# A change to a kernel

A Trainium2 kernel in Tile. Each change is traced through the code before it is run; then its result is given, and at the end why.

## The inputs

The reference program's inputs, by name, type and shape:

~~~text
x: float32 [16, 512, 512]
ctx_768: float32 [16, 120, 384]
g_xattn: float32 [1]
g_ffn: float32 [1]
L0_xattn_Wq: float32 [512, 512]
L0_xattn_bq: float32 [512]
L0_xattn_Wk: float32 [384, 512]
L0_xattn_bk: float32 [512]
L0_xattn_Wv: float32 [384, 512]
L0_xattn_bv: float32 [512]
L0_xattn_Wo: float32 [512, 512]
L0_xattn_bo: float32 [512]
L0_ffn_weight_q: int8 [512, 512]
L0_ffn_weight_scale: float32 [512]
L0_ffn_bias: float32 [512]
~~~

## The kernel

This version passes the check below.

~~~python
from contextlib import ExitStack
import concourse.bass as bass
import concourse.tile as tile
from concourse import mybir, bass_isa
from concourse.masks import make_identity
from concourse._compat import with_exitstack
FP = mybir.dt.float32
HP = mybir.dt.float16
I8 = mybir.dt.int8
I32 = mybir.dt.int32
AF = mybir.ActivationFunctionType
ALU = mybir.AluOpType
AX = mybir.AxisListType
PSUM = bass.MemoryType.PSUM
B, S, D, DC, KV = 16, 512, 512, 384, 120
NS = S // 128
NJ = 4
NG = 4
CQ = D // 128
CK = DC // 128
MAGIC = 12582912.0
PERIOD = 43.0
PBUFS = 4
XBUFS = 4
QSBUFS = 4
MSH = 2.0 ** -15
EXPMASK = 0x7F800000
@with_exitstack
def flamingo(ctx, tc, x, y, g_x, g_f, Wq, bq, Wk, bk, Wv, bv, Wo, bo, w8, wsc, fb, out):
    nc = tc.nc
    act, dve, pool, pe, sp = nc.scalar, nc.vector, nc.gpsimd, nc.tensor, nc.sync
    cp = ctx.enter_context(tc.tile_pool(name="const", bufs=1))
    xp = ctx.enter_context(tc.tile_pool(name="xp", bufs=XBUFS))
    fp = ctx.enter_context(tc.tile_pool(name="fp", bufs=2))
    ffp = ctx.enter_context(tc.tile_pool(name="ffp", bufs=4))
    hp = ctx.enter_context(tc.tile_pool(name="hp", bufs=1))
    qsp = ctx.enter_context(tc.tile_pool(name="qsp", bufs=QSBUFS))
    pp = ctx.enter_context(tc.tile_pool(name="pp", bufs=PBUFS))
    op = ctx.enter_context(tc.tile_pool(name="op", bufs=4))
    sm = ctx.enter_context(tc.tile_pool(name="sm", bufs=3))
    ps_s = ctx.enter_context(tc.tile_pool(name="ps_s", bufs=2, space=PSUM))
    ps_o = ctx.enter_context(tc.tile_pool(name="ps_o", bufs=1, space=PSUM))
    ps_g = ctx.enter_context(tc.tile_pool(name="ps_g", bufs=2, space=PSUM))
    x_v = x.rearrange("b (p s) d -> b p s d", s=NS)
    o_v = out.rearrange("b (p s) d -> b p s d", s=NS)
    xt = {}
    plan = []
    base = [0.0]
    def at(t, f, *args):
        plan.append((base[0] + t, len(plan), f, args))
    bias3 = cp.tile([128, 3, NJ], FP)
    gates = cp.tile([128, 2], FP)
    tg = cp.tile([128, 2], FP)
    mhalf = cp.tile([128, NS], FP)
    magic = cp.tile([128, 1], FP)
    ident = cp.tile([128, 128], HP)
    sel = cp.tile([KV, NG, 32], FP)
    ks = [cp.tile([97, NG, NJ, KV], HP, name=f"ks{i}") for i in range(2)]
    kd = cp.tile([128, NJ, NG, KV], HP)
    yhl = cp.tile([128, 2, DC], HP)
    part = cp.tile([128, 16], FP)
    stat = cp.tile([128, 8], FP)
    sall = cp.tile([128, 8], FP)
    p_q = cp.tile([128, 1], FP)
    s_q = cp.tile([128, 1], FP)
    bq4 = cp.tile([128, NJ], FP)
    pv = cp.tile([128, 6], FP)
    iv = cp.tile([128, 6], FP)
    s8 = cp.tile([128, 4], FP)
    ay = cp.tile([128, 1], FP)
    py64 = cp.tile([128, 1], FP)
    s_k = cp.tile([128, 1], FP)
    c_k = cp.tile([128, 1], FP)
    c_v = cp.tile([128, 1], FP)
    bks = cp.tile([128, NJ], FP)
    s_o = cp.tile([128, 1], FP)
    c_o = cp.tile([128, 1], FP)
    e_s = cp.tile([128, 1], FP)
    w_q = cp.tile([128, 2, CQ, D], HP)
    w_k = cp.tile([128, 2, CK, D], HP)
    w_v = cp.tile([128, 2, CK, D], HP)
    w_o = cp.tile([128, 2, CQ, D], HP)
    w_f = cp.tile([128, CQ * CQ, 128], HP)
    w_fv = w_f.rearrange("p (o i) n -> p i o n", i=CQ)
    bvb = cp.tile([KV, D], FP)
    bob = cp.tile([128, D], FP)
    wsb = cp.tile([128, D], FP)
    fbb = cp.tile([128, D], FP)
    s_y = s8[:, 3:4]
    def load_x(b):
        xt[b] = xp.tile([128, NS, D], FP, tag="x", name=f"x{b}")
        sp.dma_start(out=xt[b], in_=x_v[b])
    def amax(dst, src, ax):
        dve.tensor_reduce(dst, src, ax, ALU.max, apply_absolute_value=True)
    def pow2(dst, src):
        dve.tensor_scalar(dst, src, 1e-12, None, ALU.max)
        dve.tensor_single_scalar(dst.bitcast(I32), dst.bitcast(I32), EXPMASK, ALU.bitwise_and)
    def plan_S():
        wf = {}
        y_f = y.rearrange("b k d -> (b k d)").rearrange("(p f) -> p f", p=128)
        NYF = B * KV * DC // 128 // 6
        src = {"q": Wq, "k": Wk, "v": Wv}
        dst = {"q": w_q, "k": w_k, "v": w_v, "o": w_o}
        nch = {"q": CQ, "k": CK, "v": CK, "o": CQ}
        scl = {"q": s_q, "k": s8[:, 0:1], "v": s8[:, 1:2], "o": s8[:, 2:3]}
        rows = {"bv": (bvb, bv), "bo": (bob, bo), "ws": (wsb, wsc), "fb": (fbb, fb)}
        col = {"q": 0, "k": 2, "v": 4, "o": 6}
        def consts():
            pool.memset(mhalf, -0.5)
            pool.memset(magic, MAGIC)
            make_identity(nc, ident)
            pool.memset(sel, 0.0)
            for g in range(NG):
                pool.memset(sel[:, g].rearrange("p (a b) -> p a b", b=NG)[:, :, g : g + 1], 1.0)
            pool.memset(yhl, 0.0)
            pool.memset(kd, 0.0)
        def krow(i):
            pool.memset(ks[i][96:97], -(2.0 ** 15))
        def ld(w, i):
            n = min(2, nch[w] - 2 * i)
            if w == "o":
                wf[w, i] = hp.tile([128, 2, D], FP, tag=("oh", "ol")[i], name=f"wf{w}{i}")
                for j in range(NJ):
                    act.dma_start(
                        out=wf[w, i][32 * j : 32 * j + 32],
                        in_=Wo[128 * j + 64 * i : 128 * j + 64 * i + 64, :].rearrange("(g d) n -> d g n", d=32),
                    )
            else:
                wf[w, i] = pp.tile([128, 2, D], FP, tag="P", name=f"wf{w}{i}")
                act.dma_start(
                    out=wf[w, i][:, 0:n, :],
                    in_=src[w][256 * i : 256 * i + 128 * n, :].rearrange("(c p) n -> p c n", p=128),
                )
        def mx(w, i):
            n = min(2, nch[w] - 2 * i)
            amax(part[:, col[w] + i : col[w] + i + 1], wf[w, i][:, 0:n, :], AX.XY)
        def hi(w, i):
            n = min(2, nch[w] - 2 * i)
            act.activation(dst[w][:, 0, 2 * i : 2 * i + n, :], wf[w, i][:, 0:n, :], AF.Copy, scale=scl[w])
        def lo(w, i):
            n = min(2, nch[w] - 2 * i)
            dve.scalar_tensor_tensor(
                dst[w][:, 1, 2 * i : 2 * i + n, :], wf[w, i][:, 0:n, :], scl[w],
                dst[w][:, 0, 2 * i : 2 * i + n, :], ALU.mult, ALU.subtract,
            )
        def ldb():
            for i, v in enumerate((bq, bk, bv)):
                act.dma_start(out=bias3[:, i, :], in_=v.rearrange("(j p) -> p j", p=128))
        def ldg():
            act.dma_start(out=gates[:, 0:1], in_=g_x.partition_broadcast(128))
            act.dma_start(out=gates[:, 1:2], in_=g_f.partition_broadcast(128))
        def ldrow(w):
            d, v = rows[w]
            act.dma_start(out=d, in_=v.partition_broadcast(d.shape[0]))
        def gate():
            act.activation(tg, gates, AF.Tanh)
        def statq():
            amax(stat[:, 1:2], bias3[:, 0, :], AX.X)
            dve.tensor_tensor(stat[:, 0:1], part[:, 0:1], part[:, 1:2], ALU.max)
        def allq():
            pool.partition_all_reduce(sall[:, 0:2], stat[:, 0:2], 128, bass_isa.ReduceOp.max)
        def scaleq():
            dve.scalar_tensor_tensor(p_q, sall[:, 1:2], 1.0 / 512, sall[:, 0:1], ALU.mult, ALU.add)
            pow2(p_q, p_q)
            dve.reciprocal(s_q, p_q)
            dve.tensor_scalar(s_q, s_q, 8.0, None, ALU.mult)
            dve.tensor_scalar(bq4, bias3[:, 0, :], s_q, 4.0, ALU.mult, ALU.mult)
        def ldy(i):
            wf["y", i] = qsp.tile([128, NYF], FP, tag="qs", name=f"ys{i}")
            sp.dma_start(out=wf["y", i], in_=y_f[:, i * NYF : (i + 1) * NYF])
        def mxy(i):
            amax(part[:, 10 + i : 11 + i], wf["y", i], AX.X)
        def stats():
            amax(stat[:, 3:4], bias3[:, 1, :], AX.X)
            amax(stat[:, 5:6], bias3[:, 2, :], AX.X)
            for w in "kvo":
                c = col[w]
                dve.tensor_tensor(stat[:, c : c + 1], part[:, c : c + 1], part[:, c + 1 : c + 2], ALU.max)
            amax(stat[:, 7:8], part[:, 10:16], AX.X)
        def alls():
            pool.partition_all_reduce(sall[:, 2:8], stat[:, 2:8], 128, bass_isa.ReduceOp.max)
        def scales():
            dve.tensor_scalar(ay, sall[:, 7:8], float(DC), None, ALU.mult)
            dve.tensor_copy(pv[:, 0:1], sall[:, 2:3])
            dve.tensor_copy(pv[:, 1:2], sall[:, 4:5])
            dve.tensor_copy(pv[:, 2:4], sall[:, 6:8])
            dve.scalar_tensor_tensor(pv[:, 4:5], sall[:, 2:3], ay, sall[:, 3:4], ALU.mult, ALU.add)
            dve.scalar_tensor_tensor(pv[:, 5:6], sall[:, 4:5], ay, sall[:, 5:6], ALU.mult, ALU.add)
            pow2(pv, pv)
            dve.reciprocal(iv, pv)
            dve.tensor_scalar(s8, iv[:, 0:4], 8.0, None, ALU.mult)
            dve.tensor_scalar(py64, pv[:, 3:4], 1.0 / 64, None, ALU.mult)
            dve.tensor_scalar(s_k, iv[:, 4:5], 2.0 ** 9, None, ALU.mult)
            dve.scalar_tensor_tensor(c_k, pv[:, 0:1], py64, s_k, ALU.mult, ALU.mult)
            dve.tensor_scalar(bks, bias3[:, 1, :], s_k, None, ALU.mult)
        def scales2():
            dve.tensor_tensor(c_v, pv[:, 1:2], py64, ALU.mult)
            dve.tensor_scalar(s_o, iv[:, 5:6], 2.0 ** 13, None, ALU.mult)
            dve.scalar_tensor_tensor(
                e_s, pv[:, 4:5], (32.0 ** -0.5) / (32.0 * 512.0), p_q, ALU.mult, ALU.mult
            )
            dve.scalar_tensor_tensor(c_o, pv[:, 5:6], 2.0 ** -16, pv[:, 2:3], ALU.mult, ALU.mult)
            dve.tensor_tensor(c_o, c_o, tg[:, 0:1], ALU.mult)
        def gated(w, i):
            act.activation(rows[w][0], rows[w][0], AF.Copy, scale=tg[:, i : i + 1])
        def ldf():
            wf["f"] = pp.tile([128, CQ * D // 4], I32, tag="P", name="w8t")
            act.dma_start(
                out=wf["f"].rearrange("p (c n) -> p c n", c=CQ), in_=w8.rearrange("(c p) n -> p c n", p=128)
            )
        def castf():
            wf["h"] = pp.tile([128, CQ * D], HP, tag="P", name="w8h")
            act.activation(wf["h"], wf["f"].bitcast(I8), AF.Copy)
        def trf():
            sp.dma_start_transpose(w_f, wf["h"])
        t = -86
        at(t, load_x, 0)
        at(t, ld, "q", 0)
        at(t + 0.7, ld, "q", 1)
        at(t + 0.7, consts)
        at(t + 1.3, ldb)
        at(t + 3, ldg)
        at(t + 4, gate)
        for i in range(6):
            at(t + 1 + 1.7 * i, ldy, i)
            at(t + 11 + 1.7 * i, mxy, i)
        for i in range(2):
            at(t + 4.5 + i, ld, "k", i)
            at(t + 7.5 + i, mx, "q", i)
            at(t + 14.1 + i, hi, "q", i)
            at(t + 15.2 + i, lo, "q", i)
            at(t + 17.5 + 1.2 * i, mx, "k", i)
            at(t + 16.5 + i, ld, "v", i)
            at(t + 21.4 + 1.2 * i, mx, "v", i)
            at(t + 17.7 + i, ld, "o", i)
            at(t + 23.5 + 1.2 * i, mx, "o", i)
            at(t + 30 + i, hi, "k", i)
            at(t + 30.8 + i, lo, "k", i)
            at(t + 34 + i, hi, "v", i)
            at(t + 34.8 + i, lo, "v", i)
            at(t + 40 + i, hi, "o", i)
            at(t + 40.8 + i, lo, "o", i)
            at(t + 6 + 2 * i, krow, i)
        at(t + 10, statq)
        at(t + 10.5, allq)
        at(t + 12, scaleq)
        at(t + 25.5, stats)
        at(t + 26.5, alls)
        at(t + 27.5, scales)
        at(t + 31.5, scales2)
        at(t + 20, ldrow, "bv")
        at(t + 20.7, ldrow, "bo")
        at(t + 21.4, ldrow, "ws")
        at(t + 22, ldrow, "fb")
        at(t + 36, gated, "bo", 0)
        at(t + 37, gated, "ws", 1)
        at(t + 38, gated, "fb", 1)
        at(t + 35, ldf)
        at(t + 42, castf)
        at(t + 50, trf)
    def rstd_of(mv, tagp, n):
        ve = sm.tile([128, n], FP, tag=tagp + "ve", name="ve")
        pool.tensor_scalar(ve, mv[:, :, 1], 1e-5, None, ALU.add)
        r0 = sm.tile([128, n], FP, tag=tagp + "r0", name="r0")
        pool.tensor_tensor(r0, ve, mhalf[:, 0:n], ALU.pow)
        t = sm.tile([128, n], FP, tag=tagp + "t", name="t")
        pool.tensor_tensor(t, r0, r0, ALU.mult)
        pool.tensor_tensor(t, t, ve, ALU.mult)
        pool.tensor_scalar(t, t, -0.5, 1.5, ALU.mult, ALU.add)
        return r0, t
    xT, V, QS, qhl, OT = {}, {}, {}, {}, {}
    def plan_A(b):
        box = {}
        def stats(s):
            if box.get("st") is None:
                box["st"] = sm.tile([128, NS, 6], FP, tag="st1", name="st1")
                box["mv"] = sm.tile([128, NS, 2], FP, tag="mv1", name="mv1")
            dve.bn_stats(box["st"][:, s, :], xt[b][:, s, :])
            dve.bn_aggr(box["mv"][:, s, :], box["st"][:, s, :])
        def scal1():
            box["rt"] = rstd_of(box["mv"], "a", NS)
        def scal2():
            box["r4"] = sm.tile([128, NS], FP, tag="r4", name="r4")
            dve.scalar_tensor_tensor(box["r4"], box["rt"][0], 4.0, box["rt"][1], ALU.mult, ALU.mult)
            box["m4"] = sm.tile([128, NS], FP, tag="m4", name="m4")
            dve.scalar_tensor_tensor(box["m4"], box["mv"][:, :, 0], -1.0, box["r4"], ALU.mult, ALU.mult)
        def norm(s):
            box["xf", s] = ffp.tile([128, D], FP, tag="f", name="xf")
            act.activation(
                box["xf", s], xt[b][:, s, :], AF.Identity,
                bias=box["m4"][:, s : s + 1], scale=box["r4"][:, s : s + 1],
            )
        def high(s):
            if box.get("xh") is None:
                box["xh"] = hp.tile([128, NS, D], HP, tag="xh", name="xh")
            act.activation(box["xh"][:, s, :], box["xf", s], AF.Copy)
        def low(s):
            if box.get("xl") is None:
                box["xl"] = hp.tile([128, NS, D], HP, tag="xl", name="xl")
            pool.tensor_tensor(box["xl"][:, s, :], box["xf", s], box["xh"][:, s, :], ALU.subtract)
        def addb():
            pool.dma_start(out=xt[b], in_=bob.unsqueeze(1).to_broadcast([128, NS, D]), accum_op=ALU.add)
        def tr(i):
            t = hp.tile([128, NS * CQ, 128], HP, tag=f"xT{i}", name=f"xT{i}")
            sp.dma_start_transpose(t, box[("xh", "xl")[i]].rearrange("p s d -> p (s d)"))
            xT[b, i] = t.rearrange("d (s c) p -> d c s p", c=CQ)
        if b:
            at(-60, load_x, b)
        for s in range(NS):
            at(-40 + 0.7 * s, stats, s)
        at(-37, scal1)
        at(-35.6, scal2)
        for s in range(NS):
            at(-35.4 + 1.6 * s, norm, s)
            at(-34.9 + 1.6 * s, high, s)
            at(-34.3 + 1.6 * s, low, s)
        at(-9, addb)
        at(-28.9, tr, 0)
        at(-27.2, tr, 1)
    def plan_K(b):
        i = b % 2
        box = {}
        def ld():
            box["y"] = hp.tile([KV, DC], FP, tag="y", name="yt")
            sp.dma_start(out=box["y"], in_=y[b])
        def yhigh():
            act.activation(yhl[0:KV, 0, :], box["y"], AF.Copy, scale=s_y[0:KV])
        def ylow():
            dve.scalar_tensor_tensor(
                yhl[0:KV, 1, :], box["y"], s_y[0:KV], yhl[0:KV, 0, :], ALU.mult, ALU.subtract
            )
        def tr():
            box["yT"] = hp.tile([128, 2, CK, 128], HP, tag="yT", name="yT")
            sp.dma_start_transpose(
                box["yT"].rearrange("d h c p -> d (h c) p"), yhl.rearrange("p h d -> p (h d)")
            )
        def kproj():
            yT = box["yT"]
            pk = ps_g.tile([128, NJ, KV], FP, tag="g", name="pk")
            for j in range(NJ):
                n = 0
                for c in range(CK):
                    for (wi, yi) in ((0, 0), (0, 1), (1, 0)):
                        pe.matmul(
                            pk[:, j, :], w_k[:, wi, c, 128 * j : 128 * j + 128], yT[:, yi, c, 0:KV],
                            start=n == 0, stop=n == 3 * CK - 1,
                        )
                        n += 1
            box["pk"] = pk
        def kfull():
            box["kf"] = hp.tile([128, NJ, KV], FP, tag="kf", name="kf")
            dve.scalar_tensor_tensor(
                box["kf"], box["pk"], c_k, bks.unsqueeze(2).to_broadcast([128, NJ, KV]),
                ALU.mult, ALU.add,
            )
        def khigh():
            box["kh"] = hp.tile([128, NJ, KV], HP, tag="kh", name="kh")
            act.activation(box["kh"], box["kf"], AF.Copy)
        def klow():
            box["kl"] = hp.tile([128, NJ, KV], HP, tag="kl", name="kl")
            pool.tensor_tensor(box["kl"], box["kf"], box["kh"], ALU.subtract)
        def dkd(g):
            r = slice(32 * g, 32 * g + 32)
            act.activation(kd[r, :, g, :], box["kf"][r], AF.Copy)
        def dks(g):
            r = slice(32 * g, 32 * g + 32)
            sp.dma_start(out=ks[i][0:32, g], in_=box["kh"][r])
            sp.dma_start(out=ks[i][32:64, g], in_=box["kh"][r])
            sp.dma_start(out=ks[i][64:96, g], in_=box["kl"][r])
        def vproj():
            yT = box["yT"]
            box["pv"] = pvv = ps_g.tile([KV, D], FP, tag="g", name="pvv")
            n = 0
            for c in range(CK):
                for (yi, wi) in ((0, 0), (0, 1), (1, 0)):
                    pe.matmul(
                        pvv, yT[:, yi, c, 0:KV], w_v[:, wi, c, :], start=n == 0, stop=n == 3 * CK - 1
                    )
                    n += 1
        def vfull():
            V[b] = fp.tile([KV, D], FP, tag="V", name="V")
            dve.scalar_tensor_tensor(V[b], box["pv"], c_v[0:KV], bvb, ALU.mult, ALU.add)
        at(-66, ld)
        at(-50, yhigh)
        at(-49.3, ylow)
        at(-48.5, tr)
        at(-40.5, kproj)
        at(-38.3, kfull)
        at(-37.6, khigh)
        at(-37, klow)
        for g in range(NG):
            at(-36.9 + 0.7 * g, dkd, g)
            at(-26 + 2 * g, dks, g)
        at(-7.0, vproj)
        at(-5.0, vfull)
    def plan_Q(b):
        box = {}
        def proj(j):
            box["p", j] = pq = ps_g.tile([128, S], FP, tag="g", name="pq")
            n = 0
            for c in range(CQ):
                for (wi, xi) in ((0, 0), (0, 1), (1, 0)):
                    pe.matmul(
                        pq.rearrange("p (s t) -> p s t", t=128),
                        w_q[:, wi, c, 128 * j : 128 * j + 128], xT[b, xi][:, c],
                        start=n == 0, stop=n == 3 * CQ - 1,
                    )
                    n += 1
        def high(j):
            if qhl.get(b) is None:
                qhl[b] = fp.tile([128, NJ, S], HP, tag="qh", name="qh")
            act.activation(qhl[b][:, j, :], box["p", j], AF.Identity, bias=bq4[:, j : j + 1])
        def low(j):
            if box.get("ql") is None:
                box["ql"] = hp.tile([128, NJ, S], HP, tag="xl", name="ql")
            dve.scalar_tensor_tensor(
                box["ql"][:, j, :], box["p", j], bq4[:, j : j + 1], qhl[b][:, j, :],
                ALU.add, ALU.subtract,
            )
        def qs_of(g):
            if QS.get((b, g)) is None:
                QS[b, g] = qsp.tile([97, NJ, S], HP, tag="qs", name=f"qs{b}_{g}")
            return QS[b, g]
        def stack(g):
            t = qs_of(g)
            r = slice(32 * g, 32 * g + 32)
            sp.dma_start(out=t[0:32], in_=qhl[b][r])
            sp.dma_start(out=t[32:64], in_=box["ql"][r])
            sp.dma_start(out=t[64:96], in_=qhl[b][r])
        def mx(j, s, n):
            if n == 2:
                pm = ps_s.tile([128, 2, 512], FP, tag="s", name="pm")
            else:
                pm = ps_g.tile([128, 1, 512], FP, tag="g", name="pm")
            box["m", j, s] = pm
            for k in range(n):
                pe.matmul(pm[:, k, 0 : NG * KV], qhl[b][:, j, 128 * (s + k) : 128 * (s + k) + 128],
                          kd[:, j], start=True, stop=True)
        def red(j, s, n):
            if box.get("M") is None:
                box["M"] = sm.tile([128, NS, NG, NJ], FP, tag="M", name="M")
            pm = box["m", j, s][:, :, 0 : NG * KV].rearrange("p s (g k) -> p s g k", k=KV)
            dve.tensor_reduce(box["M"][:, s : s + n, :, j], pm, AX.X, ALU.max)
        def mh():
            box["Mh"] = sm.tile([128, NS, NG * NJ], HP, tag="Mh", name="Mh")
            dve.tensor_scalar(box["Mh"], box["M"].rearrange("p s g j -> p s (g j)"), MSH, None, ALU.mult)
        def mt():
            box["pmt"] = pmt = ps_g.tile([16, S], FP, tag="g", name="pmt")
            for s in range(NS):
                pe.matmul(pmt[:, 128 * s : 128 * s + 128], box["Mh"][:, s, :], ident, start=True, stop=True)
        def me():
            box["mT"] = hp.tile([16, S], HP, tag="mT", name="mT")
            act.activation(box["mT"], box["pmt"], AF.Copy)
        def row(g):
            sp.dma_start(out=qs_of(g)[96:97], in_=box["mT"][4 * g : 4 * g + 4, :])
        for j in range(NJ):
            t = -24.6 + 2.7 * j
            at(t, proj, j)
            at(t + 2.7, high, j)
            at(t + 3.3, low, j)
            n = 2 if j < 2 else 1
            for s in range(0, NS, n):
                at(-21 + 1.05 * (NS * j + s), mx, j, s, n)
                at(-20.65 + 1.05 * (NS * j + s), red, j, s, n)
        for g in range(NG):
            at(-13 + 2 * g, stack, g)
            at(-3.2 + 0.66 * g, row, g)
        at(-4.4, mh)
        at(-4.2, mt)
        at(-3.8, me)
    def plan_D(b):
        i = b % 2
        last = b == B - 1
        cols = [slice(0, S // 2), slice(S // 2, S)] if last else [slice(0, S)]
        box = {}
        P = {}
        def sc(g, h):
            box["s", g, h] = pss = ps_s.tile([KV, 2, S], FP, tag="s", name="pss")
            for k in range(2):
                j = 2 * h + k
                pe.matmul(pss[:, k, :], ks[i][:, g, j, :], QS[b, g][:, j, :], start=True, stop=True)
        def ex(g, h):
            P[g, h] = pp.tile([KV, 2, S], FP, tag="P", name="P")
            act.activation(P[g, h], box["s", g, h], AF.Exp, scale=e_s[0:KV])
        def av(g):
            if box.get("den") is None:
                box["den"] = ps_o.tile([128, S], FP, tag="den", name="den")
            box["o"] = po = ps_o.tile([128, S], FP, tag="o", name="po")
            for j in range(NJ):
                r = slice(32 * j, 32 * j + 32)
                pe.matmul(po[r], V[b][:, 128 * j + 32 * g : 128 * j + 32 * g + 32],
                          P[g, j // 2][:, j % 2, :], start=True, stop=True, tile_position=(0, 32 * j))
            for j in range(NJ):
                r = slice(32 * j, 32 * j + 32)
                pe.matmul(box["den"][r], sel[:, g, :], P[g, j // 2][:, j % 2, :],
                          start=g == 0, stop=g == NG - 1, tile_position=(0, 32 * j))
        def ev(g):
            box["u", g] = op.tile([128, S], FP, tag="ou", name="ou")
            act.activation(box["u", g], box["o"], AF.Copy, scale=s_o)
        def rec(c):
            if box.get("rc") is None:
                box["rc"] = hp.tile([128, S], FP, tag="rc", name="rc")
            dve.reciprocal(box["rc"][:, cols[c]], box["den"][:, cols[c]])
        def shuf(g, c):
            box["R", g, c] = ffp.tile([128, D], FP, tag="f", name="R")[:, 0 : S // len(cols)]
            dve.stream_shuffle(box["R", g, c], box["rc"][:, cols[c]], [g] * 32)
        def mul(g, c):
            u = box["u", g][:, cols[c]]
            eng = dve if last else pool
            eng.tensor_tensor(u, u, box["R", g, c], ALU.mult)
        def high(g, c):
            if OT.get((b, 0)) is None:
                OT[b, 0] = hp.tile([128, NG, S], HP, tag="oh", name="oh")
            act.activation(OT[b, 0][:, g, cols[c]], box["u", g][:, cols[c]], AF.Copy)
        def low(g, c):
            if OT.get((b, 1)) is None:
                OT[b, 1] = hp.tile([128, NG, S], HP, tag="ol", name="ol")
            pool.tensor_tensor(
                OT[b, 1][:, g, cols[c]], box["u", g][:, cols[c]], OT[b, 0][:, g, cols[c]], ALU.subtract
            )
        for g in range(NG):
            for h in range(2):
                t = 1.5 + 2.05 * (2 * g + h)
                at(t, sc, g, h)
                at(t + 0.6, ex, g, h)
            at(t + 1.5, av, g)
            at(t + 3.5, ev, g)
        for c in range(len(cols)):
            at(19 + 6 * c, rec, c)
            for g in range(NG):
                at(22.4 + 0.65 * g + 6 * c, shuf, g, c)
                at((23.0, 24.1, 26.4, 28.7)[g] + 6 * c, mul, g, c)
                at((24.3, 25.4, 27.7, 30.0)[g] + 6 * c, high, g, c)
                at((25.3, 27.6, 29.9, 31.0)[g] + 6 * c, low, g, c)
    def plan_W(b):
        box = {}
        last = b == B - 1
        units = [(0,), (1,), (2,), (3,)] if last else [(0, 1), (2, 3)]
        slots = units if last else [(0, 1, 2, 3)]
        def span(ss):
            return slice(ss[0], ss[-1] + 1)
        def wo(p, g):
            if g == 0:
                box["w", p] = ps_s.tile([128, 2, D], FP, tag="s", name="pw")
            for k, s in enumerate(units[p]):
                for n, (oi, wi) in enumerate(((0, 0), (0, 1), (1, 0))):
                    pe.matmul(box["w", p][:, k, :], OT[b, oi][:, g, 128 * s : 128 * s + 128],
                              w_o[:, wi, g, :], start=g == 0 and n == 0, stop=g == NG - 1 and n == 2)
        def res(p):
            x1 = xt[b][:, span(units[p]), :]
            w = box["w", p][:, 0 : len(units[p]), :]
            dve.scalar_tensor_tensor(x1, w, c_o, x1, ALU.mult, ALU.add)
        def st2(s):
            if box.get("st") is None:
                for k, n in (("st", 6), ("mv", 2)):
                    box[k] = sm.tile([128, NS, n], FP, tag=k + "2", name=k)
                for k in ("am", "nm", "r", "qs", "a", "xs"):
                    box[k] = sm.tile([128, NS], FP, tag=k + "2", name=k)
            dve.bn_stats(box["st"][:, s, :], xt[b][:, s, :])
            dve.bn_aggr(box["mv"][:, s, :], box["st"][:, s, :])
        def neg(p):
            q = span(units[p])
            pool.tensor_scalar(box["nm"][:, q], box["mv"][:, q, 0], -1.0, None, ALU.mult)
        def cen(s):
            if box.get("xc") is None:
                box["xc"] = hp.tile([128, NS, D], FP, tag="xc", name="xc")
            act.activation(box["xc"][:, s, :], xt[b][:, s, :], AF.Identity, bias=box["nm"][:, s : s + 1])
        def mxa(s):
            amax(box["am"][:, s : s + 1], box["xc"][:, s, :], AX.X)
        def addb():
            pool.dma_start(out=xt[b], in_=fbb.unsqueeze(1).to_broadcast([128, NS, D]), accum_op=ALU.add)
        def scal1(k):
            q = span(slots[k])
            r0, t = rstd_of(box["mv"][:, q], "w", len(slots[k]))
            pool.tensor_tensor(box["r"][:, q], r0, t, ALU.mult)
        def scal2(k):
            q = span(slots[k])
            a = box["a"][:, q]
            dve.tensor_tensor(a, box["am"][:, q], box["r"][:, q], ALU.mult)
            dve.tensor_scalar(a, a, 1e-6, None, ALU.max)
            ra = sm.tile([128, NS], FP, tag="ra", name="ra")[:, q]
            dve.reciprocal(ra, a)
            dve.scalar_tensor_tensor(box["qs"][:, q], ra, 127.0, box["r"][:, q], ALU.mult, ALU.mult)
        def scal3(k):
            q = span(slots[k])
            pool.tensor_scalar(box["xs"][:, q], box["a"][:, q], 1.0 / 127.0, None, ALU.mult)
        def quant(s):
            xc = box["xc"]
            act.activation(xc[:, s, :], xc[:, s, :], AF.Identity, bias=magic, scale=box["qs"][:, s : s + 1])
        def integ(s):
            if box.get("q") is None:
                box["q"] = hp.tile([128, NS, D], HP, tag="xq", name="xq")
            dve.tensor_scalar(box["q"][:, s, :], box["xc"][:, s, :], MAGIC, None, ALU.subtract)
        def tr(k):
            if box.get("T") is None:
                box["T"] = hp.tile([128, NS * CQ, 128], HP, tag="xqT", name="xqT")
            ss = slots[k]
            sp.dma_start_transpose(
                box["T"][:, CQ * ss[0] : CQ * (ss[-1] + 1), :],
                box["q"][:, span(ss), :].rearrange("p s d -> p (s d)"),
            )
        def ffn(s):
            box["f", s] = pf = ps_g.tile([128, D], FP, tag="g", name="pf")
            for c in range(CQ):
                pe.matmul(pf.rearrange("p (o n) -> p o n", n=128), box["T"][:, s * CQ + c, :],
                          w_fv[:, c], start=c == 0, stop=c == CQ - 1)
        def deq(s):
            box["t", s] = ffp.tile([128, D], FP, tag="f", name="t")
            dve.scalar_tensor_tensor(
                box["t", s], box["f", s], box["xs"][:, s : s + 1], wsb, ALU.mult, ALU.mult
            )
        def fin(s):
            x1 = xt[b][:, s, :]
            eng = dve if last else pool
            eng.tensor_tensor(x1, box["t", s], x1, ALU.add)
        def store(k):
            q = span(slots[k])
            sp.dma_start(out=o_v[b, :, q, :], in_=xt[b][:, q, :])
        z = 10 if last else 0
        for p in range(len(units)):
            w = 11.2 / len(units)
            for g in range(NG):
                at(29 + z + w * p + w / 4 * g, wo, p, g)
            at(36 + z + 13.6 / len(units) * p, res, p)
        for s in range(NS):
            t = 37.3 + 6.8 * (s // 2) + 0.7 * (s % 2) + 2 * z
            at(t, st2, s)
            for p, u in enumerate(units):
                if u[-1] == s:
                    at(t + 0.8, neg, p)
            at(t + 1.6, cen, s)
            at(t + 2.3, mxa, s)
            at(2 * z + 48.4 + 0.72 * s, quant, s)
            at(2 * z + 49.2 + 0.72 * s, integ, s)
            at(2 * z + 56.5 + 1.7 * s, ffn, s)
            at(2 * z + 57.5 + 1.7 * s, deq, s)
            at(2 * z + 58.3 + 1.7 * s, fin, s)
        at(2 * z + 48.5, addb)
        for k in range(len(slots)):
            at(2 * z + 46.0 + 0.6 * k, scal1, k)
            at(2 * z + 47.6 + 0.6 * k, scal2, k)
            at(2 * z + 48.2 + 0.6 * k, scal3, k)
            at(2 * z + 52.2 + 0.6 * k, tr, k)
            at(2 * z + 66 + 0.6 * k, store, k)
    plan_S()
    for b in range(B):
        base[0] = PERIOD * b
        for p in (plan_A, plan_K, plan_Q, plan_D, plan_W):
            p(b)
    for _, _, f, args in sorted(plan, key=lambda p: p[:2]):
        f(*args)
_INS = [
    "x", "ctx_768", "g_xattn", "g_ffn", "L0_xattn_Wq", "L0_xattn_bq", "L0_xattn_Wk", "L0_xattn_bk",
    "L0_xattn_Wv", "L0_xattn_bv", "L0_xattn_Wo", "L0_xattn_bo", "L0_ffn_weight_q",
    "L0_ffn_weight_scale", "L0_ffn_bias",
]
def build(nc, args):
    with tile.TileContext(nc) as tc, tc.manual_schedule():
        flamingo(tc, *args)
def kernel(**inputs):
    import numpy as _np
    import concourse.bacc as _bacc
    from concourse.bass_utils import run_bass_kernel_spmd as _run
    nc = _bacc.Bacc("TRN2", target_bir_lowering=False, num_devices=1)
    arrays, args = {}, []
    for name in _INS:
        a = _np.ascontiguousarray(inputs[name])
        if a.dtype.itemsize == 1:
            a = a.view(_np.int32)
        arrays[f"in_{name}_dram"] = a
        args.append(
            nc.dram_tensor(f"in_{name}_dram", a.shape, mybir.dt.from_np(a.dtype), kind="ExternalInput").ap()
        )
    args.append(nc.dram_tensor("out_0_dram", (B, S, D), FP, kind="ExternalOutput").ap())
    build(nc, args)
    r = _run(nc, [arrays], core_ids=[0])
    return r.results[0]["out_0_dram"]
~~~

## The check

Each version is built for the chip and then run in the instruction-level simulator with its race detector on. The run must end, and the outputs must be finite and agree with the reference within bounds. A version can fail by a data race, a semaphore race, a deadlock, NaN or inf, wrong values, a read of memory that it has not written, or a refusal by the build. The simulator fills memory that was never written with NaN and refuses most reads of bytes that still belong to an earlier tile. Tile gives a tile its slot at its first write; tiles of one tag take their slots in the order in which the code first writes them, while other ready work may be reordered; a deadlock over slots is found when the kernel is built.

## Change 1, to the kernel above

~~~diff
--- before.py
+++ after.py
@@ -86,7 +86,7 @@
     bob = cp.tile([128, D], FP)
     wsb = cp.tile([128, D], FP)
     fbb = cp.tile([128, D], FP)
-    s_y = s8[:, 3:4]
+    s_y = s8[:, 1:2]
     def load_x(b):
         xt[b] = xp.tile([128, NS, D], FP, tag="x", name=f"x{b}")
         sp.dma_start(out=xt[b], in_=x_v[b])
@@ -98,11 +98,11 @@
     def plan_S():
         wf = {}
         y_f = y.rearrange("b k d -> (b k d)").rearrange("(p f) -> p f", p=128)
-        NYF = B * KV * DC // 128 // 6
+        NYF = y.shape[0] * KV * DC // 128 // 6
         src = {"q": Wq, "k": Wk, "v": Wv}
         dst = {"q": w_q, "k": w_k, "v": w_v, "o": w_o}
         nch = {"q": CQ, "k": CK, "v": CK, "o": CQ}
-        scl = {"q": s_q, "k": s8[:, 0:1], "v": s8[:, 1:2], "o": s8[:, 2:3]}
+        scl = {"q": s_q, "k": s8[:, 0:1], "v": s8[:, 2:3], "o": s8[:, 3:4]}
         rows = {"bv": (bvb, bv), "bo": (bob, bo), "ws": (wsb, wsc), "fb": (fbb, fb)}
         col = {"q": 0, "k": 2, "v": 4, "o": 6}
         def consts():
@@ -126,7 +126,12 @@
                         in_=Wo[128 * j + 64 * i : 128 * j + 64 * i + 64, :].rearrange("(g d) n -> d g n", d=32),
                     )
             else:
-                wf[w, i] = pp.tile([128, 2, D], FP, tag="P", name=f"wf{w}{i}")
+                if w != "v":
+                    wf[w, i] = pp.tile([128, 2, D], FP, tag="P", name=f"wf{w}{i}")
+                else:
+                    if wf.get("v") is None:
+                        wf["v"] = hp.tile([128, NS, D], FP, tag="xc", name="wfv")
+                    wf[w, i] = wf["v"][:, 2 * i : 2 * i + 2, :]
                 act.dma_start(
                     out=wf[w, i][:, 0:n, :],
                     in_=src[w][256 * i : 256 * i + 128 * n, :].rearrange("(c p) n -> p c n", p=128),
@@ -134,14 +139,18 @@
         def mx(w, i):
             n = min(2, nch[w] - 2 * i)
             amax(part[:, col[w] + i : col[w] + i + 1], wf[w, i][:, 0:n, :], AX.XY)
+        def scl_w(w, i):
+            n = min(2, nch[w] - 2 * i)
+            act.activation(wf[w, i][:, 0:n, :], wf[w, i][:, 0:n, :], AF.Copy, scale=scl[w])
         def hi(w, i):
             n = min(2, nch[w] - 2 * i)
-            act.activation(dst[w][:, 0, 2 * i : 2 * i + n, :], wf[w, i][:, 0:n, :], AF.Copy, scale=scl[w])
+            act.activation(dst[w][:, 0, 2 * i : 2 * i + n, :], wf[w, i][:, 0:n, :], AF.Copy)
         def lo(w, i):
             n = min(2, nch[w] - 2 * i)
-            dve.scalar_tensor_tensor(
-                dst[w][:, 1, 2 * i : 2 * i + n, :], wf[w, i][:, 0:n, :], scl[w],
-                dst[w][:, 0, 2 * i : 2 * i + n, :], ALU.mult, ALU.subtract,
+            eng = dve if w == "q" else pool
+            eng.tensor_tensor(
+                dst[w][:, 1, 2 * i : 2 * i + n, :], wf[w, i][:, 0:n, :],
+                dst[w][:, 0, 2 * i : 2 * i + n, :], ALU.subtract,
             )
         def ldb():
             for i, v in enumerate((bq, bk, bv)):
@@ -170,93 +179,111 @@
             sp.dma_start(out=wf["y", i], in_=y_f[:, i * NYF : (i + 1) * NYF])
         def mxy(i):
             amax(part[:, 10 + i : 11 + i], wf["y", i], AX.X)
-        def stats():
+        def pair(c, w):
+            dve.tensor_tensor(stat[:, c : c + 1], part[:, col[w] : col[w] + 1],
+                              part[:, col[w] + 1 : col[w] + 2], ALU.max)
+        def statk():
             amax(stat[:, 3:4], bias3[:, 1, :], AX.X)
-            amax(stat[:, 5:6], bias3[:, 2, :], AX.X)
-            for w in "kvo":
-                c = col[w]
-                dve.tensor_tensor(stat[:, c : c + 1], part[:, c : c + 1], part[:, c + 1 : c + 2], ALU.max)
-            amax(stat[:, 7:8], part[:, 10:16], AX.X)
-        def alls():
-            pool.partition_all_reduce(sall[:, 2:8], stat[:, 2:8], 128, bass_isa.ReduceOp.max)
-        def scales():
-            dve.tensor_scalar(ay, sall[:, 7:8], float(DC), None, ALU.mult)
-            dve.tensor_copy(pv[:, 0:1], sall[:, 2:3])
-            dve.tensor_copy(pv[:, 1:2], sall[:, 4:5])
-            dve.tensor_copy(pv[:, 2:4], sall[:, 6:8])
-            dve.scalar_tensor_tensor(pv[:, 4:5], sall[:, 2:3], ay, sall[:, 3:4], ALU.mult, ALU.add)
-            dve.scalar_tensor_tensor(pv[:, 5:6], sall[:, 4:5], ay, sall[:, 5:6], ALU.mult, ALU.add)
-            pow2(pv, pv)
-            dve.reciprocal(iv, pv)
-            dve.tensor_scalar(s8, iv[:, 0:4], 8.0, None, ALU.mult)
-            dve.tensor_scalar(py64, pv[:, 3:4], 1.0 / 64, None, ALU.mult)
-            dve.tensor_scalar(s_k, iv[:, 4:5], 2.0 ** 9, None, ALU.mult)
+            pair(2, "k")
+            amax(stat[:, 4:5], part[:, 10:16], AX.X)
+        def allk():
+            pool.partition_all_reduce(sall[:, 2:5], stat[:, 2:5], 128, bass_isa.ReduceOp.max)
+        def scalek():
+            dve.tensor_copy(pv[:, 0:2], sall[:, 2:5:2])
+            dve.tensor_scalar(ay, sall[:, 4:5], float(DC), None, ALU.mult)
+            dve.scalar_tensor_tensor(pv[:, 2:3], sall[:, 2:3], ay, sall[:, 3:4], ALU.mult, ALU.add)
+            pow2(pv[:, 0:3], pv[:, 0:3])
+            dve.reciprocal(iv[:, 0:3], pv[:, 0:3])
+            dve.tensor_scalar(s8[:, 0:2], iv[:, 0:2], 8.0, None, ALU.mult)
+        def scalek2():
+            dve.tensor_scalar(py64, pv[:, 1:2], 1.0 / 64, None, ALU.mult)
+            dve.tensor_scalar(s_k, iv[:, 2:3], 2.0 ** 9, None, ALU.mult)
             dve.scalar_tensor_tensor(c_k, pv[:, 0:1], py64, s_k, ALU.mult, ALU.mult)
             dve.tensor_scalar(bks, bias3[:, 1, :], s_k, None, ALU.mult)
-        def scales2():
-            dve.tensor_tensor(c_v, pv[:, 1:2], py64, ALU.mult)
+            dve.scalar_tensor_tensor(
+                e_s, pv[:, 2:3], (32.0 ** -0.5) / (32.0 * 512.0), p_q, ALU.mult, ALU.mult
+            )
+        def statv():
+            amax(stat[:, 6:7], bias3[:, 2, :], AX.X)
+            pair(5, "v")
+            pair(7, "o")
+        def allv():
+            pool.partition_all_reduce(sall[:, 5:8], stat[:, 5:8], 128, bass_isa.ReduceOp.max)
+        def scalev():
+            dve.tensor_copy(pv[:, 3:5], sall[:, 5:8:2])
+            dve.scalar_tensor_tensor(pv[:, 5:6], sall[:, 5:6], ay, sall[:, 6:7], ALU.mult, ALU.add)
+            pow2(pv[:, 3:6], pv[:, 3:6])
+            dve.reciprocal(iv[:, 3:6], pv[:, 3:6])
+            dve.tensor_scalar(s8[:, 2:4], iv[:, 3:5], 8.0, None, ALU.mult)
+        def scalev2():
+            dve.tensor_tensor(c_v, pv[:, 3:4], py64, ALU.mult)
             dve.tensor_scalar(s_o, iv[:, 5:6], 2.0 ** 13, None, ALU.mult)
-            dve.scalar_tensor_tensor(
-                e_s, pv[:, 4:5], (32.0 ** -0.5) / (32.0 * 512.0), p_q, ALU.mult, ALU.mult
-            )
-            dve.scalar_tensor_tensor(c_o, pv[:, 5:6], 2.0 ** -16, pv[:, 2:3], ALU.mult, ALU.mult)
+            dve.scalar_tensor_tensor(c_o, pv[:, 5:6], 2.0 ** -16, pv[:, 4:5], ALU.mult, ALU.mult)
             dve.tensor_tensor(c_o, c_o, tg[:, 0:1], ALU.mult)
         def gated(w, i):
             act.activation(rows[w][0], rows[w][0], AF.Copy, scale=tg[:, i : i + 1])
         def ldf():
-            wf["f"] = pp.tile([128, CQ * D // 4], I32, tag="P", name="w8t")
+            wf["f"] = hp.tile([128, 2 * D], I32, tag="xq", name="w8t")[:, 0 : CQ * D // 4]
             act.dma_start(
                 out=wf["f"].rearrange("p (c n) -> p c n", c=CQ), in_=w8.rearrange("(c p) n -> p c n", p=128)
             )
         def castf():
-            wf["h"] = pp.tile([128, CQ * D], HP, tag="P", name="w8h")
+            wf["h"] = hp.tile([128, CQ * D], HP, tag="xqT", name="w8h")
             act.activation(wf["h"], wf["f"].bitcast(I8), AF.Copy)
         def trf():
             sp.dma_start_transpose(w_f, wf["h"])
-        t = -86
+        t = -96
         at(t, load_x, 0)
-        at(t, ld, "q", 0)
-        at(t + 0.7, ld, "q", 1)
-        at(t + 0.7, consts)
-        at(t + 1.3, ldb)
-        at(t + 3, ldg)
-        at(t + 4, gate)
+        for i in range(2):
+            at(t + 0.1 + 0.5 * i, ld, "q", i)
+        at(t + 1.2, ldb)
         for i in range(6):
-            at(t + 1 + 1.7 * i, ldy, i)
-            at(t + 11 + 1.7 * i, mxy, i)
+            at(t + 1.5 + 0.6 * i, ldy, i)
+        at(t + 1, consts)
         for i in range(2):
-            at(t + 4.5 + i, ld, "k", i)
-            at(t + 7.5 + i, mx, "q", i)
-            at(t + 14.1 + i, hi, "q", i)
-            at(t + 15.2 + i, lo, "q", i)
-            at(t + 17.5 + 1.2 * i, mx, "k", i)
-            at(t + 16.5 + i, ld, "v", i)
-            at(t + 21.4 + 1.2 * i, mx, "v", i)
-            at(t + 17.7 + i, ld, "o", i)
-            at(t + 23.5 + 1.2 * i, mx, "o", i)
-            at(t + 30 + i, hi, "k", i)
-            at(t + 30.8 + i, lo, "k", i)
-            at(t + 34 + i, hi, "v", i)
-            at(t + 34.8 + i, lo, "v", i)
-            at(t + 40 + i, hi, "o", i)
-            at(t + 40.8 + i, lo, "o", i)
-            at(t + 6 + 2 * i, krow, i)
-        at(t + 10, statq)
-        at(t + 10.5, allq)
-        at(t + 12, scaleq)
-        at(t + 25.5, stats)
-        at(t + 26.5, alls)
-        at(t + 27.5, scales)
-        at(t + 31.5, scales2)
-        at(t + 20, ldrow, "bv")
-        at(t + 20.7, ldrow, "bo")
-        at(t + 21.4, ldrow, "ws")
-        at(t + 22, ldrow, "fb")
-        at(t + 36, gated, "bo", 0)
-        at(t + 37, gated, "ws", 1)
-        at(t + 38, gated, "fb", 1)
-        at(t + 35, ldf)
-        at(t + 42, castf)
+            at(t + 5 + 0.5 * i, ld, "k", i)
+            at(t + 7.5 + 0.5 * i, ld, "v", i)
+            at(t + 9 + 1.9 * i, ld, "o", i)
+        at(t + 13, ldg)
+        for i, w in enumerate(("bv", "bo", "fb", "ws")):
+            at(t + 14 + 0.6 * i, ldrow, w)
+        at(t + 17, ldf)
+        for i in range(2):
+            at(t + 5 + 1.8 * i, krow, i)
+            at(t + 8.7 + 1.1 * i, mx, "q", i)
+            at(t + 12.8 + 1.1 * i, scl_w, "q", i)
+            at(t + 13.2 + 1.1 * i, hi, "q", i)
+            at(t + 15.2 + 1.1 * i, lo, "q", i)
+            at(t + 21.3 + 1.1 * i, mx, "k", i)
+            at(t + 25 + i, scl_w, "k", i)
+            at(t + 25.6 + i, hi, "k", i)
+            at(t + 26.5 + i, lo, "k", i)
+            at(t + 25 + i, mx, "v", i)
+            at(t + 28 + i, mx, "o", i)
+            at(t + 33 + i, scl_w, "v", i)
+            at(t + 33.5 + i, hi, "v", i)
+            at(t + 34 + i, lo, "v", i)
+            at(t + 37 + i, scl_w, "o", i)
+            at(t + 37.5 + i, hi, "o", i)
+            at(t + 38 + i, lo, "o", i)
+        at(t + 11, statq)
+        at(t + 11.2, allq)
+        at(t + 11.7, scaleq)
+        for i in range(6):
+            at(t + (12.7, 13.8, 14.9, 18, 19.1, 20.2)[i], mxy, i)
+        at(t + 23, statk)
+        at(t + 23.3, allk)
+        at(t + 23.7, scalek)
+        at(t + 24.7, scalek2)
+        at(t + 30.5, statv)
+        at(t + 31, allv)
+        at(t + 31.4, scalev)
+        at(t + 32, gate)
+        at(t + 32.3, scalev2)
+        at(t + 42, gated, "bo", 0)
+        at(t + 43, gated, "ws", 1)
+        at(t + 44, gated, "fb", 1)
+        at(t + 45, castf)
         at(t + 50, trf)
     def rstd_of(mv, tagp, n):
         ve = sm.tile([128, n], FP, tag=tagp + "ve", name="ve")
~~~

### Trace

1. Diff, in order.
 - `s_y` moves to `s8[:, 1:2]`; `NYF` takes `y.shape[0]`; `scl` for "v" and "o" moves to s8 columns 2 and 3.
 - `ld`: "v" loads into one `hp` tile, tag "xc", viewed in two halves.
 - `scl_w` is new (ScalarE, in place); `hi` loses its scale; `lo` becomes a plain subtract, on GpSimd for k, v and o.
 - `stats/alls/scales/scales2` split into a k/y part and a v/o part, with renumbered columns of `stat`, `sall`, `pv`, `iv`, `s8`.
 - `ldf` and `castf` move from tag "P" to tags "xq" and "xqT".
 - The schedule of `plan_S` starts at -96 with new times.

2. `NYF`: y is viewed as "b k d" with b = 16, so 16·120·384/128/6 = 960. The columns `i * NYF : (i + 1) * NYF` for i = 0..5 cover 0..5760, the full row of `y_f`. The value is unchanged.

3. Column map. Does every reader name the quantity its writer put there?
 - `mx` writes part 0,1 (q), 2,3 (k), 4,5 (v), 6,7 (o); `mxy` writes 10..15.
 - `statk` writes stat 3 = bk, 2 = k (`pair(2, "k")` reads part 2,3), 4 = y. `allk` reduces 2:5, all three written.
 - `statv` writes 6 = bv, 5 = v (part 4,5), 7 = o (part 6,7). `allv` reduces 5:8, all three written.
 - `sall[:, 2:5:2]` is columns 2,4, so pv0 = k and pv1 = y; `sall[:, 5:8:2]` is 5,7, so pv3 = v and pv4 = o. Both copies are two wide on each side.
 - pv2 = k·ay + bk, with ay = 384·y from column 4. pv5 = v·ay + bv from columns 5 and 6.
 - `s8[:, 0:2]` = k,y and `s8[:, 2:4]` from `iv[:, 3:5]` = v,o. These match the new `scl` and `s_y`.

4. Consumers of these. `py64` takes pv1 (y), `s_k` takes iv2, `c_k` takes pv0, `e_s` takes pv2 and p_q, `c_v` takes pv3, `s_o` takes iv5, and `c_o` takes pv5 and pv4 (o). Each is the same quantity as under the old numbers. `c_o` also needs `tg`: `gate` is at t+32 and `scalev2` at t+32.3, so the writer is traced first.

5. Does any first read precede its write in the trace? The plan is sorted by time.
 - q: mx 8.7, 9.8; statq 11; allq 11.2; scaleq 11.7; scl_w 12.8, 13.9; hi 13.2, 14.3; lo 15.2, 16.3.
 - y: mxy from 12.7 to 20.2. k: mx 21.3, 22.4; statk 23; allk 23.3; scalek 23.7; scalek2 24.7; scl_w 25, 26; hi 25.6, 26.6; lo 26.5, 27.5.
 - v/o: mx 25, 26 and 28, 29; statv 30.5; allv 31; scalev 31.4. v: scl_w 33, 34; hi 33.5, 34.5; lo 34, 35. o: scl_w 37, 38; hi 37.5, 38.5; lo 38, 39.
 Every amax of a raw weight precedes the in-place `scl_w` that overwrites it. All scalars precede their readers, and `yhigh` at -50 reads s8 column 1, written at -72.3.

6. Values of the split. `pow2` keeps only exponent bits, so the scales are powers of two and `scl_w` is exact in fp32. `hi` then rounds the scaled value to fp16, and `lo` subtracts that from the scaled value, as `mult, subtract` did. The weight times 8/pow2 stays below 16, inside fp16. No change of result.

7. Engine legality. `lo` on GpSimd reads fp32 and fp16 and writes fp16, all in SBUF; `w_k`, `w_v`, `w_o` and the staging tiles are SBUF. The Trainium skill forbids GpSimd only PSUM here. `scl_w` with a [128,1] scale is a form ScalarE takes. Strided fp32 `tensor_copy` on VectorE is aligned to 4 bytes.

8. "v" in tag "xc". The tile is [128,4,512] fp32, 8192 bytes, the same as `box["xc"]`. i = 0 loads chunks 0,1; i = 1 has n = min(2, 3-2) = 1 and loads chunk 2. Chunk 3 is never written: is it read? `mx`, `scl_w`, `hi`, `lo` all slice `0:n`, so no. Only slot: `cen` of batch 0 writes first near 38.9, and all users of wfv are at or before -61, so the slot is released by earlier work.

9. "xq" and "xqT". `w8t` is [128,1024] int32, 4096 bytes, as `box["q"]` is (4·512·2). The slice 0:512 holds CQ·128 int32, filled whole by `ldf` at -79. `castf` at -51 reads it as int8, 512·4 = 2048 elements, into `w8h`, 4096 bytes. `trf` at -46 reads that whole tile. The next writers are `integ` at 49.2 and `tr` at 52.2. Is the bitcast of a slice sound? The last dim has step 1, so bytes 0..2047 of each partition are named; similarly `pv[:, 0:3].bitcast(I32)` keeps a 4-byte element. Nothing printed limits bitcast to whole tiles.

10. Tag "P": now q0, q1, k0, k1 are the only staging users, four for PBUFS = 4, so none waits. The first `P[g, h]` at 1.5+0.6 comes after `lo` of k at -68.5. Tags "oh"/"ol" are as before, released by `lo` of o at -57. No tag grew, so a space sum is unnecessary.

11. Slot deadlock in tag "qs"? Six ys tiles share four slots. `ldy(4)` at t+3.9 on SP waits for `mxy(0)` at t+12.7. VectorE before that has mx q, statq, scaleq; they need ScalarE-issued loads and GpSimd `allq`, none behind SP's blocked load. `mxy(0)` needs `ldy(0)`, issued earlier. Then ldy(4), ldy(5) proceed, and mxy(4) at 19.1 follows. VectorE's `lo` of q at 15.2 waits for ScalarE's `hi` at 13.2, which waits for scaleq at 11.7. No cycle. SP's next job is `plan_K` `ld` at -66.

12. GpSimd order: consts, krow, allq, allk, lo k, allv, lo v, lo o. Its waits are on ScalarE `hi` (26.6, 34.5, 38.5) and VectorE `stat*`, each traced earlier. ScalarE waits for scalek 23.7 and scalev 31.4, neither of which needs a later `lo`. The order is acyclic.

13. Ordering of accesses: every new access is through pool tiles under Tile, with no manual semaphore. The in-place `scl_w` after VectorE's amax is a tracked write after read, and `hi` on the same engine after it is a tracked read after write.

14. Forecast: no fault is met. The riskiest access is the renumbered scalars with the raw weights overwritten in place; `scl = {... "v": s8[:, 2:3], "o": s8[:, 3:4]}` agrees with `dve.tensor_scalar(s8[:, 2:4], iv[:, 3:5], 8.0, None, ALU.mult)`, and the times put amax first. The residual doubt is the builder's handling of a sliced bitcast. The version is expected to pass.

Verdict before the run: it passes the check (chance of passing: 89 in 100).

### Result

The version passed the check.

## Why change 1 passed

A near version read memory that it had not written, or went out of bounds:

~~~text
RuntimeError: Attempt to read data for sbuf tensor w_k_123 (id: 36) accessed memory that's uninitialized
~~~

From that version to this one:

~~~diff
--- before.py
+++ after.py
@@ -233,5 +233,5 @@
         def trf():
             sp.dma_start_transpose(w_f, wf["h"])
-        t = -66
+        t = -96
         at(t, load_x, 0)
         for i in range(2):
~~~

The place that could most easily break is the distance between the setup and batch 0, because every call that `at` records is sorted by time before it is traced, and a reader traced ahead of its writer has nothing to depend on. The line that keeps it right is `t = -96`. With it `hi("k")` is traced at -70.4 and -69.4 and `lo("k")` at -69.5 and -68.5, while `at(-40.5, kproj)` for batch 0 reads both halves of `w_k` later. `scalek`, which writes `s_y`, is at -72.3, ahead of `yhigh` at -50.

The near version differs only in `t = -66`. There `hi("k")` moves to -40.4 and -39.4 and `lo("k")` to -39.5 and -38.5, so the matmuls of `kproj` at -40.5 come before any write of `w_k`. That is the tensor in the message. `scalek` moves to -42.3, so `yhigh` at -50 would read `s8` unwritten as well; the message does not name it, and why `w_k` was reported first is not settled.

The rule comes from the code (`sorted(plan, ...)`) together with the message. A simulator pass settles nothing about the chip; a chip run is not run.

The trace in hindsight. Step 5 decided it: it replayed the sorted times and put `yhigh` at -50 after the write of s8 column 1 at -72.3, which recounts as -96 + 23.7. It did not compare `kproj` at -40.5 with the writes of `w_k`, the pair that the near version's message names, so that margin, from -68.5 to -40.5, stayed uncounted; the one it did count, from -72.3 to -50, is the narrower. Step 9 leaned on an absence, "Nothing printed limits bitcast to whole tiles"; the pass settles that for the builder and simulator, and with it the doubt repeated in step 14. The slot questions of steps 8 to 11 also close with the pass.

To carry over. When a change shifts the start time of a setup plan sorted with the batch plans, compare the last write of each weight and scale with its first reader in batch 0, `kproj` and `yhigh` here.
